# A change to a kernel

A Trainium2 kernel in raw Bass. Each change is traced through the code before it is run; then its result is given, and at the end why.

## The inputs

The reference program's inputs, by name, type and shape:

~~~text
L0_attn_x: float32 [1, 2048, 512]
L0_attn_W_qkv: float32 [512, 1536]
L0_attn_b_qkv: float32 [1536]
L0_attn_W_out: float32 [512, 512]
L0_attn_b_out: float32 [512]
L0_ffn_W1: float32 [2048, 512]
L0_ffn_W2: float32 [512, 2048]
L0_ffn_W3: float32 [2048, 512]
L0_c: float32 [1, 512]
L0_wmod: float32 [512, 3072]
L1_attn_Wq: float32 [512, 512]
L1_attn_bq: float32 [512]
L1_attn_Wk: float32 [512, 512]
L1_attn_bk: float32 [512]
L1_attn_Wv: float32 [512, 512]
L1_attn_bv: float32 [512]
L1_attn_Wo: float32 [512, 512]
L1_attn_bo: float32 [512]
L1_ffn_gate_w: float32 [1408, 512]
L1_ffn_up_w: float32 [1408, 512]
L1_ffn_down_w: float32 [512, 1408]
L1_ffn_gate_s: float32 [1408]
L1_ffn_up_s: float32 [1408]
L1_ffn_down_s: float32 [512]
L1_c: float32 [1, 512]
L1_wmod: float32 [512, 3072]
~~~

## The kernel

This version passes the check below. Parts that the changes do not touch are left out, as marked.

~~~python
from contextlib import ExitStack
import concourse.bass as bass
from concourse import mybir
F32 = mybir.dt.float32
F32R = mybir.dt.float32r
BF16 = mybir.dt.bfloat16
ALU = mybir.AluOpType
ACT = mybir.ActivationFunctionType
AX_X = mybir.AxisListType.X
P = 128
S = 2048
D = 512
# ... lines 13 to 15 left out
KT = D // P
T = S // P
NB = S // 512
# ... lines 19 to 26 left out
def build_program(nc, a, out):
    with ExitStack() as whole:
# ... lines 29 to 31 left out
        def sem(ctx, name):
# ... lines 33 to 35 left out
            if id(ctx) not in held:
                held[id(ctx)] = []
                if ctx is not whole:
# ... lines 39 to 49 left out
        tokens_a = sb(whole, "tokens_a", [P, T, D])
# ... lines 51 to 70 left out
        class Norm:
            def __init__(self, ctx, tag, src, shift, scale, ht_hi, ht_lo, used=None, zbufs=2, alloc=None, z=None, places=(0,) * NB, casts=False, z_of=None, h_of=None, ht_of=None):
# ... lines 73 to 82 left out
                self.z = z if z is not None else None if z_of else alloc(tag + "z", [P, zbufs, TB, D])
# ... lines 84 to 127 left out
            def first_tensor(self, pe):
                for t in range(TB):
                    pe.wait_ge(self.z_ready, t + 1)
                    for k in range(2):
                        last = nc.tensor.transpose(self.turn_bank(k)[:, t * P:(t + 1) * P],
                                                   self.z[:, 0, t, k * P:(k + 1) * P], ident[:])
                        if t == TB - 1:
                            last.then_inc(self.turned, 1)
            def tensor(self, pe, b, first=0, end=KT):
                pe.wait_ge(self.z_ready, TB * (b + 1))
                for k in range(first, end):
                    i = KT * b + k
                    if i >= 2:
                        pe.wait_ge(self.h_ready, i - 1)
                    for t in range(TB):
                        last = nc.tensor.transpose(self.turn_bank(i)[:, t * P:(t + 1) * P],
                                                   self.z_of(b)[:, t, k * P:(k + 1) * P], ident[:])
                    last.then_inc(self.turned, 1)
            def h_scalar(self, act, b):
                def hi(k):
                    i = KT * b + k
                    if self.used and b >= 2 and k == 0:
                        self.used(act, b)
                    act.wait_ge(self.h_ready, i + 1)
                    nc.scalar.copy(self.ht_of(b)[0][:, k, :], self.h_of(b)[:, i % 2, :]).then_inc(self.hi_ready, 1)
                for k in range(KT):
                    i = KT * b + k
                    act.wait_ge(self.turned, i + 1)
                    if i >= 2:
                        act.wait_ge(self.ht_ready, i - 1)
                    nc.scalar.activation(self.h_of(b)[:, i % 2, :], self.turn_bank(i)[:], ACT.Identity,
                                         bias=self.shift[:, k:k + 1],
                                         scale=self.scale[:, k:k + 1]).then_inc(self.h_ready, 1)
                    if k % 2:
                        hi(k - 1)
                        if self.casts:
                            hi(k)
            def split_vector(self, dve, b):
                for k in range(KT):
                    i = KT * b + k
                    if k % 2 and not self.casts:
                        dve.wait_ge(self.h_ready, i + 1)
                        nc.vector.tensor_copy(self.ht_of(b)[0][:, k, :], self.h_of(b)[:, i % 2, :]).then_inc(self.hi_ready, 1)
                    dve.wait_ge(self.hi_ready, i + 1)
                    nc.vector.tensor_tensor(self.ht_of(b)[1][:, k, :], self.h_of(b)[:, i % 2, :],
                                            self.ht_of(b)[0][:, k, :], ALU.subtract).then_inc(self.ht_ready, 1)
        HALF = 6
        def product(dst, lhs, rhs, n, first=True, last=True, before=None, behind=None):
            for i in range(n):
                if before:
                    before(i)
                lh, ll = lhs(i)
                rh, rl = rhs(i)
                nc.tensor.matmul(dst, lh, rh, start=(first and i == 0), stop=False)
                nc.tensor.matmul(dst, lh, rl, start=False, stop=False)
                mm = nc.tensor.matmul(dst, ll, rh, start=False, stop=(last and i == n - 1))
                if behind and i < n - 1:
                    behind(i)
            return mm
        def project_out(ctx, alloc, tag, next_w, bias, src, src_ready, res_ready, there, raw=early_square):
# ... lines 188 to 204 left out
            class Parts:
# ... lines 206 to 244 left out
                def bias_gpsimd(pool, tiles=range(T)):
                    pool.wait_ge(bias_gated, 1)
                    for t in tiles:
                        res_ready(pool, t)
                        nc.gpsimd.tensor_tensor(x[:, t, :], x[:, t, :], bias_row[:], ALU.add).then_inc(xb_ready, 1)
# ... lines 250 to 283 left out
                def tensor(pe, i):
                    pe.wait_ge(c_ready, i + 1)
                    for t in range(2):
                        n = 2 * i + t
                        if n >= 4:
                            pe.wait_ge(x_ready, n - 3)
                        c = slice(P * t, P * t + P)
                        for g in range(G):
                            if n == 0:
                                pe.wait_ge(w_ready, g + 1)
                            mm = product(bank[2 + n % 4][:], lambda _: (c_hi[:, i % 2, g, c], c_lo[:, i % 2, g, c]),
                                         lambda _: (w_hi[:, g, :], w_lo[:, g, :]), 1, first=(g == 0), last=(g == G - 1))
                        mm.then_inc(proj, 1)
# ... lines 297 to 304 left out
        def winograd_forward(alloc, sem_, tag, layer, gate_w, up_w, down_w, hidden, out_p, norm, rows_t, spare, pre,
                             gate_s=None, up_s=None, down_s=None, store=None, next_w=None):
            NCH = hidden // P
            UNITS = 2 * NCH
            mixed = down_s is None
            DOWN_BANKS = 2 if mixed else 3
# ... lines 311 to 327 left out
            if mixed:
# ... lines 329 to 379 left out
            if mixed:
# ... lines 381 to 389 left out
            def segment(u):
                p, ch = divmod(u, NCH)
                s = next(i for i in range(SEGS) if SEG_AT[i] <= ch < SEG_AT[i + 1])
                return SEGS * p + s, ch - SEG_AT[s]
            def chunks_of(q):
                s = q % SEGS
                return range(SEG_AT[s], SEG_AT[s + 1])
            def last_unit(q):
                return NCH * (q // SEGS) + chunks_of(q)[-1]
            def d_before(q):
                return sum(len(chunks_of(i)) for i in range(q))
            def product_bank(u, j):
                return bank[(7 * u + j) % 5]
            def hid_at(q, c, b):
                return c if b == 0 else 2 if c else 3 + q % 2
            def hidden_half(lo, q, c, b):
                at = hid_at(q, c, b)
                if at == 4:
                    return (hid_lo4 if lo else hid_hi4)[:, :]
# ... lines 409 to 423 stand in the diff
                    return []
                if len(chunks_of(q)) == 1:
                    return [(q - 1, t) for t in range(8)]
                return [(q - 1, 4 * c + t) for t in range(4)]
# ... lines 428 to 433 stand in the diff
            class Stage:
                products_done, all_products = mm, 7 * UNITS
                hidden_done, all_hidden = hid_s, 2 * UNITS
                products_taken, taken_34 = taken, taken_count(UNITS, 3)
                added, downed, half_tiles, all_tiles = x_added, down_mm, 8 * SEGS, 16 * SEGS
                def first_sync(sp):
                    sp.wait_ge(out_p.weights_ready, KT)
                    sp.wait_ge(out_p.bias_multiplied, 1)
                    Stage.load_unit(sp, 0)
                def load_unit(sp, u):
                    c = slice(P * (u % NCH), P * (u % NCH) + P)
                    low, high, other = raw(u, 0, 2), raw(u, 5, 6), raw(u, 7, 8)
                    up_rows = tile_rows(up_w)[:, :, c]
                    sp.dma_start(low.rearrange("p s k d -> p (s k) d"), tile_rows(gate_w)[:, :, c]).then_inc(raw_loaded[u % 2], 16)
                    sp.dma_start(other[:, 0, :, :], up_rows[:, 0:2, :]).then_inc(raw_loaded[u % 2], 16)
                    sp.dma_start(high[:, 0, :, :], up_rows[:, 2:4, :]).then_inc(raw_loaded[u % 2], 16)
                def load_down(sp, q):
                    n = len(chunks_of(q))
                    rows = slice(P * chunks_of(q)[0], P * chunks_of(q)[0] + P * n)
                    if q:
                        sp.wait_ge(m_ready if mixed else d_ready, d_before(q))
                    sp.dma_start(raw_d[:, 0:n, :], tile_rows(down_w[rows, :])).then_inc(d_loaded, 16)
                def sync(sp):
                    if not mixed:
# ... lines 458 to 461 left out
                    sp.wait_ge(out_p.multiplied, T)
# ... lines 463 to 466 left out
                    for u in range(UNITS):
                        if u + 2 < UNITS:
                            sp.wait_ge(a_ready, 4 * (u + 1))
                            Stage.load_unit(sp, u + 2)
                        q, c = segment(u)
                        if c == (q == 0) and q + 1 < 2 * SEGS:
                            Stage.load_down(sp, q + 1)
                        if next_w is not None and u == UNITS - 2:
                            sp.wait_ge(a_ready, 4 * (u + 1))
                            sp.dma_start(early_square, tile_rows(next_w)).then_inc(early_loaded, 16)
                        if store is not None and u == NCH + 4:
                            Stage.store_pass(sp, 0)
                    if store is not None:
                        Stage.store_pass(sp, 1)
                        sp.wait_ge(stored, 16 * T)
# ... lines 482 to 521 left out
                def gpsimd(pool):
                    for u in range(UNITS):
                        if u:
                            Stage.weight_lo_gpsimd(pool, u, 3)
                        if u + 1 < UNITS:
# ... lines 527 to 529 left out
                        q, c = segment(u)
# ... lines 531 to 548 left out
                def first_weight_lo_vector(dve):
                    for i, (lo, hi) in enumerate(BATCH):
                        dve.wait_ge(a_hi_s, i + 1)
                        nc.vector.tensor_tensor(a_lo[:, lo:hi, :, :], raw(0, lo, hi), a_hi[:, lo:hi, :, :],
                                                ALU.subtract).then_inc(a_ready, 1)
# ... lines 554 to 569 left out
                def tensor(pe, turn, behind):
                    def gate_up(u, j):
# ... lines 572 to 575 left out
                        elif 2 <= n < 5:
                            pe.wait_ge(out_p.ready, T - 5 + n)
# ... lines 578 to 601 left out
                                lambda i: (hidden_half(0, q, i, t // 4)[:, tc], hidden_half(1, q, i, t // 4)[:, tc]),
                                lambda i: (dh[:, q % 2, i, :], dl[:, q % 2, i, :]), len(chunks_of(q))).then_inc(down_mm, 1)
                    def mix(q, c):
                        n = 2 * q + c
                        pe.wait_ge(m_ready, n + 1)
                        if n == 0:
                            pe.wait_ge(norm.h_ready, KT * NB)
                        else:
                            pe.wait_ge(d_ready, n)
                        nc.tensor.matmul(bank[7][:], hadamard[:], dh[:, q % 2, c, :], start=True, stop=False)
                        nc.tensor.matmul(bank[7][:], hadamard[:], dl[:, q % 2, c, :], start=False, stop=True).then_inc(mix_mm, 1)
                    def gate_up_and_mix(u, j):
                        gate_up(u, j)
                        for q, c in mixes(u, j):
                            mix(q, c)
                    for u in range(UNITS):
                        first, middle, last = place_of(u)
                        for j in range(4):
# ... lines 620 to 639 stand in the diff
                    if u:
                        act.wait_ge(hid_s, half_count(u, 0))
                    nc.scalar.copy(trunk, product_bank(u, 0)[:]).then_inc(copied, 1)
                def scalar(act, last_h, behind):
                    def silu(u, b):
                        act.wait_ge(taken, taken_count(u + 1, 6 if b else 1))
                        value = gate1 if b else gate0
                        nc.scalar.activation(value, value, ACT.Silu, scale=1.0 if mixed else gs[:, u % NCH:u % NCH + 1]).then_inc(silu_s, 1)
                    def hidden_hi(u, b):
                        q, c = segment(u)
                        act.wait_ge(hid_s, half_count(u + 1, b))
                        if b == 0 and q:
                            act.wait_ge(down_mm, 8 * (q - 1) + 4)
                        elif c and q:
                            act.wait_ge(down_mm, 8 * (q - 1) + 8)
                        elif b and q >= 2:
                            act.wait_ge(down_mm, 8 * (q - 2) + 8)
                        if u == 1:
                            act.wait_ge(a_ready, 8)
                        nc.scalar.copy(hidden_half(0, q, c, b), made[b]).then_inc(hid_hi_s, 1)
                    def down_hi(q):
                        for c in range(len(chunks_of(q))):
                            act.wait_ge(d_gated, d_before(q) + c + 1)
                            if c == 0 and q >= 2:
                                act.wait_ge(down_mm, 8 * (q - 1))
                            nc.scalar.copy(dh[:, q % 2, c, :], raw_d[:, c, :]).then_inc(m_hi_s if mixed else d_hi_s, 1)
                    def mixed_hi(q, c):
                        act.wait_ge(mix_mm, 2 * q + c + 1)
                        nc.scalar.copy(dh[:, q % 2, c, :], bank[7][:]).then_inc(d_hi_s, 1)
                    if not mixed:
                        act.wait_ge(scales_loaded, 64)
                    for u in range(UNITS):
# ... lines 672 to 686 stand in the diff
                            for i in range(2):
                                Stage.weight_hi_scalar(act, u + 1, i)
                                if u == NCH - 1:
                                    for j in (2 * i, 2 * i + 1):
                                        Stage.operand_hi_scalar(act, 1, j)
                            Stage.weight_hi_scalar(act, u + 1, 2)
                        if u == NCH - 1:
                            Stage.operand_hi_scalar(act, 1, 4)
# ... lines 695 to 706 stand in the diff
                    silu(UNITS - 1, 1)
                    hidden_hi(UNITS - 1, 1)
                    if behind:
                        behind.first_scalar(act)
                def vector(dve, last_z, behind):
                    def add_gate0(u):
                        dve.wait_ge(mm, made_count(u + 1, 1))
                        dve.wait_ge(copied, u + 1)
                        if u:
                            dve.wait_ge(hid_lo_s if mixed else hid_s, half_count(u, 0))
                        nc.vector.tensor_tensor(gate0, product_bank(u, 1)[:], trunk, ALU.add).then_inc(taken, 1)
                    def add_trunk2(u):
                        dve.wait_ge(mm, made_count(u + 1, 2))
                        dve.wait_ge(taken, taken_count(u + 1, 1))
                        nc.vector.tensor_tensor(trunk, product_bank(u, 2)[:], trunk, ALU.add).then_inc(taken, 1)
                    def add_gate1_part(u):
                        dve.wait_ge(mm, made_count(u + 1, 3))
                        dve.wait_ge(taken, taken_count(u + 1, 2))
                        if u:
                            dve.wait_ge(hid_lo_s if mixed else hid_s, half_count(u, 1))
# ... lines 727 to 742 left out
                    def make_hidden(u, b):
# ... lines 744 to 749 left out
                        if mixed:
# ... lines 751 to 755 left out
                    def hidden_lo(u, b):
                        q, c = segment(u)
# ... lines 758 to 767 left out
                    def down_lo(q):
                        if q == 0:
                            dve.wait_ge(norm.turned, KT * NB)
                        for c in range(len(chunks_of(q))):
                            dve.wait_ge(m_hi_s if mixed else d_hi_s, d_before(q) + c + 1)
                            nc.vector.tensor_tensor(dl[:, q % 2, c, :], raw_d[:, c, :], dh[:, q % 2, c, :],
                                                    ALU.subtract).then_inc(m_ready if mixed else d_ready, 1)
                    def mixed_lo(q, c):
                        dve.wait_ge(d_hi_s, 2 * q + c + 1)
                        nc.vector.tensor_tensor(dl[:, q % 2, c, :], bank[7][:], dh[:, q % 2, c, :],
                                                ALU.subtract).then_inc(d_ready, 1)
                    for u in range(UNITS):
                        first, middle, last = place_of(u)
                        if u:
                            add_gate1(u - 1)
                            make_hidden(u - 1, 1)
                        if u == NCH:
                            Stage.operand_lo_vector(dve, 1, 3)
# ... lines 786 to 797 stand in the diff
                            Stage.operand_lo_vector(dve, 1, 4)
                        for q, t in first:
                            add_x(q, t)
                        add_trunk3(u)
                        add_up1(u)
                        if u == NCH - 1:
                            Stage.operand_lo_vector(dve, 1, 0)
                        if u == NCH:
                            Stage.operand_lo_vector(dve, 1, 5)
                        for q, t in middle:
                            add_x(q, t)
                        if u == NCH - 1:
                            Stage.operand_lo_vector(dve, 1, 1)
                        if u == NCH:
                            Stage.operand_lo_vector(dve, 1, 6)
                        q, c = segment(u)
# ... lines 814 to 830 stand in the diff
                    make_hidden(UNITS - 1, 1)
                    hidden_lo(UNITS - 1, 1)
                    if behind:
                        behind.first_vector(dve)
                    for t in range(8):
                        add_x(2 * SEGS - 1, t)
                def scales_vector(dve):
                    if mixed:
                        dve.wait_ge(scales_loaded, 16)
                        nc.vector.tensor_scalar(drow[:], drow[:], float(hidden) ** -0.5, None, ALU.mult).then_inc(drow_ready, 1)
                    else:
                        dve.wait_ge(scales_loaded, 64)
                        nc.vector.tensor_tensor(drow[:], drow[:], gate[:], ALU.mult).then_inc(drow_ready, 1)
            return Stage
        def projection_and_pairs(out_p, norm, ffn, rows_t, more_tensor, more_vector, used, prepared=1, behind=None):
            def rows_scalar(act, b):
                for k in range(KT):
                    act.wait_ge(norm.turned, KT * b + k + 1)
                    nc.scalar.activation(rows_t[:, k, 512 * b:512 * b + 512], norm.turn_bank(KT * b + k)[:], ACT.Identity,
                                         bias=norm.shift[:, k:k + 1], scale=norm.scale[:, k:k + 1]).then_inc(norm.h_ready, 1)
            def tensor(pe):
                for b in range(NB):
                    for part in range(2):
                        if b + 1 < NB:
                            more_tensor(pe, b + 1, part)
                        out_p.tensor(pe, 2 * b + part)
                    if 0 < b < NB - 1:
                        norm.tensor(pe, b - 1)
                ffn.tensor(pe, lambda b, half: norm.tensor(pe, b, first=2 * half, end=2 * half + 2), behind)
            def scalar(act):
                if prepared > 1:
                    act.wait_ge(out_p.parts_ready, prepared)
                else:
                    out_p.hi_scalar(act, 1)
                for b in range(NB):
                    if b + 1 < NB:
                        out_p.hi_scalar(act, 2 * b + 2)
                    if b:
# ... lines 869 to 877 stand in the diff
                    if b == 2:
                        used(act)
                        rows_scalar(act, 1)
                        for j in (6, 3, 2):
                            ffn.operand_hi_scalar(act, 0, j)
                    if b == NB - 1:
                        ffn.operand_hi_scalar(act, 0, 4)
                        rows_scalar(act, 2)
                        ffn.snapshot_scalar(act, 0)
                        ffn.operand_hi_scalar(act, 0, 5)
                norm.std_scalar(act, NB - 1)
                ffn.scalar(act, lambda: rows_scalar(act, NB - 1), behind)
            def statistics(dve, b):
                dve.wait_ge(out_p.ready, TB * (b + 1))
                norm.stats_vector(dve, b)
            def vector(dve):
                for b in range(NB):
                    if 2 * b + 1 >= prepared:
# ... lines 896 to 898 left out
                    if b + 1 < NB:
                        more_vector(dve, b + 1, 0)
                    if b == NB - 1:
                        ffn.token_sum_vector(dve, 0)
                        ffn.operand_lo_vector(dve, 0, 6)
                        ffn.token_sum_vector(dve, 1)
                        ffn.operand_lo_vector(dve, 0, 3)
                    if b:
                        statistics(dve, b - 1)
                    if b + 1 < NB:
                        more_vector(dve, b + 1, 1)
                    if b == NB - 1:
                        ffn.operand_lo_vector(dve, 0, 2)
                    if b:
                        norm.z_vector(dve, b - 1)
                    if b == NB - 1:
                        ffn.token_sum_vector(dve, 2)
# ... lines 916 to 923 stand in the diff
                dve.wait_ge(out_p.ready, TB * NB - 2)
                norm.half_stats_vector(dve, NB - 1, 0)
                out_p.add_vector(dve, 2 * NB - 1)
                ffn.operand_lo_vector(dve, 0, 4)
                ffn.token_sum_vector(dve, 3)
                dve.wait_ge(out_p.ready, TB * NB)
                norm.stats_vector(dve, NB - 1, halves=(1,))
                ffn.operand_lo_vector(dve, 0, 5)
                ffn.vector(dve, lambda: norm.z_vector(dve, NB - 1), behind)
            return tensor, scalar, vector
        def linear_projections(ctx, alloc, kv, k_sum, before):
            qt = tokens_b[:, :].rearrange("p (g t) -> p g t", g=G)
            ht = [[alloc(f"ht5_{part}{q}", [P, KT, 512], F32R) for part in ("hi", "lo")] for q in range(2)]
            w_hi = alloc("w5_hi", [P, 3, KT, D], F32R)
            w_lo = alloc("w5_lo", [P, 3, KT, D], F32R)
            w_raw = [early_square] + [alloc(f"w5_raw{i}", [P, KT, D])[:] for i in (1, 2)]
            bq = alloc("bq", [P, KT])
# ... lines 941 to 943 left out
            decay_col = alloc("decay_col", [P, T])
# ... lines 945 to 957 left out
            decay_loaded = [sem(ctx, f"decay_loaded{b}") for b in range(NB)]
            proj5 = sem(ctx, "proj5")
            q_relued = sem(ctx, "q_relued")
            read5 = sem(ctx, "read5")
            k_ready = sem(ctx, "k_ready")
            kv_mm = sem(ctx, "kv_mm")
            ones_ready = sem(ctx, "ones5_ready")
            PER = G + 2 * TB
            norm = Norm(ctx, "n3_", lambda b, t: x[:, TB * b + t, :], mod_cols[:, 1, SA, :],
                        mod_cols[:, 1, CA, :], None, None, used=lambda act, b: act.wait_ge(proj5, PER * (b - 1)),
                        zbufs=1, alloc=alloc, casts=True, z_of=lambda b: z if b else first_z,
                        h_of=lambda b: h if b else first_h, ht_of=lambda b: ht[b % 2])
            def block_order(b, item, hooks):
                for m in range(PER):
                    item(b, m)
                    if m in hooks and b + 1 < NB:
                        hooks[m](b + 1)
# ... lines 975 to 989 stand in the diff
                    act.wait_ge(early_loaded, QUERY1)
                    for k in range(KT):
                        nc.scalar.copy(w_hi[:, 0, k, :], w_raw[0][:, k, :]).then_inc(w_hi_ready, 1)
                def first_vector(dve):
                    norm.split_vector(dve, 0)
                def sync(sp):
                    sp.wait_ge(before.downed, before.all_tiles - 8)
                    sp.dma_start(bq[:], a["bq"]).then_inc(small_loaded, 16)
                    sp.dma_start(bk[:], a["bk"].broadcast_to([P, D])).then_inc(small_loaded, 16)
                    sp.dma_start(bv[:], a["bv"].broadcast_to([P, D])).then_inc(small_loaded, 16)
                    sp.dma_start(decay_col[:], a["decay_col"]).then_inc(small_loaded, 16)
                    sp.dma_start(bd_mask[:], a["const"][:, 6 * P:7 * P]).then_inc(small_loaded, 16)
                    sp.dma_start(head_mask[:], a["const"][:, 7 * P:8 * P].rearrange("p (g e) -> p g e", g=G)).then_inc(small_loaded, 16)
                    load_decay(sp, 0)
                    sp.wait_ge(before.products_done, before.all_products)
                    for i in range(1, 3):
                        sp.dma_start(w_raw[i], tile_rows(a["w_qkv1"][i])).then_inc(w_loaded[i], 16)
                    sp.wait_ge(w_ready, KT)
                    load_early_projection(sp, a["w_out1"], 1)
                    for b in range(1, NB):
                        sp.wait_ge(read5, PER * (b - 1) + G)
                        load_decay(sp, b)
                def gpsimd(pool):
                    for k in range(KT):
                        pool.wait_ge(w_hi_ready, k + 1)
# ... lines 1015 to 1019 left out
                def tensor(pe):
                    def kv_step(i):
                        pe.wait_ge(k_ready, i + 1)
                        pe.wait_ge(read5, PER * (i // TB) + G + 2 * (i % TB) + 2)
                        for g in range(G):
                            first = i == 0 and g % 2 == 0
                            mm = nc.tensor.matmul(bank[6 + g // 2][:, (g % 2) * kv_cols:(g % 2 + 1) * kv_cols],
                                                  k_tile[:, i % 2, P * g:P * g + P], v_tile[:, i % 2, g, :],
                                                  start=first, stop=(i == T - 1), skip_group_check=True)
                        mm.then_inc(kv_mm, 1)
                    def item(b, m):
                        n = PER * b + m
                        if n >= 4:
                            pe.wait_ge(read5, n - 3)
                        elif n >= 2:
                            pe.wait_ge(before.added, before.all_tiles)
                        else:
                            pe.wait_ge(before.hidden_done, before.all_hidden)
                        def chunk_ready(k):
                            pe.wait_ge(norm.ht_ready, KT * b + k + 1)
                            if b == 0:
                                pe.wait_ge(w_ready, k + 1)
                        dst = bank[2 + n % 4][:]
                        if m < G:
                            c = slice(P * m, P * m + P)
                            mm = product(dst, lambda k: (w_hi[:, 0, k, c], w_lo[:, 0, k, c]),
                                         lambda k: (norm.ht_of(b)[0][:, k, :], norm.ht_of(b)[1][:, k, :]), KT,
                                         before=chunk_ready if m == 0 else None)
                        else:
                            i = 1 + (m - G) % 2
                            if b == 0 and m < G + 2:
                                pe.wait_ge(w_ready, KT + i)
                            at = P * ((m - G) // 2)
                            c = slice(at, at + P)
                            mm = product(dst, lambda k: (norm.ht_of(b)[0][:, k, c], norm.ht_of(b)[1][:, k, c]),
                                         lambda k: (w_hi[:, i, k, :], w_lo[:, i, k, :]), KT)
                        mm.then_inc(proj5, 1)
                        if m >= G and (m - G) % 2 == 0 and TB * b + (m - G) // 2 >= 1:
                            kv_step(TB * b + (m - G) // 2 - 1)
                    pe.wait_ge(ones_ready, 1)
                    for b in range(NB):
                        block_order(b, item, {HALF - 1: lambda nb: norm.tensor(pe, nb)})
                    kv_step(T - 1)
# ... lines 1063 to 1085 left out
                def vector(dve):
# ... lines 1087 to 1121 left out
                    for b in range(NB):
                        block_order(b, item, {1: lambda nb: norm.stats_vector(dve, nb),
                                              3: lambda nb: norm.z_vector(dve, nb),
                                              HALF - 1: lambda nb: norm.split_vector(dve, nb)})
                    dve.wait_ge(kv_mm, T)
# ... lines 1127 to 1132 left out
        with ExitStack() as ctx:
# ... lines 1134 to 1141 left out
            x0 = sb(mem, "x0", [P, T, D])
# ... lines 1143 to 1210 left out
            tokens_b = sb(whole, "tokens_b", [P, T * D], side="right")
# ... lines 1212 to 1264 left out
            DURING = [range(0)] * (2 * PER + 6) + [range(16 * i // 6, 16 * (i + 1) // 6) for i in range(6)] + \
# ... lines 1266 to 1411 left out
            def qkv_tensor(pe):
# ... lines 1413 to 1440 left out
                def item(b, m):
                    cols = norm.cols(b)
                    n = PER * b + m
                    tiles = DURING[n]
                    def maxima(k):
                        for slot in tiles[k:k + 1]:
# ... lines 1447 to 1458 left out
                    if m < 2 * G:
                        i, c = m // G, slice(P * (m % G), P * (m % G) + P)
                        mm = product(dst, lambda k: (w_hi[:, i, k, c], w_lo[:, i, k, c]),
                                     lambda k: (ht_hi[:, k, cols], ht_lo[:, k, cols]), KT,
                                     before=chunk_ready if m == 0 else None, behind=maxima)
                    else:
                        at = cols.start + P * (m - 2 * G)
                        c = slice(at, at + P)
                        mm = product(dst, lambda k: (ht_hi[:, k, c], ht_lo[:, k, c]),
                                     lambda k: (w_hi[:, 2, k, :], w_lo[:, 2, k, :]), KT, behind=maxima)
# ... lines 1469 to 1474 left out
                norm.first_tensor(pe)
                norm.tensor(pe, 0, first=2)
# ... lines 1477 to 1520 left out
            def qkv_vector(dve):
# ... lines 1522 to 1595 left out
                norm.split_vector(dve, 0)
# ... lines 1597 to 1603 left out
                for b in range(NB):
                    block_order(b, item, modulate, {1: stats, 3: lambda nb: norm.z_vector(dve, nb),
                                                    HALF - 1: lambda nb: norm.split_vector(dve, nb)})
# ... lines 1607 to 1722 left out
            def attend_tensor(pe):
# ... lines 1724 to 1752 left out
                def phase(s, half):
                    tiles = max_of_quad[2 * s + half]
                    for h in range(4):
                        score(s, half, h)
                        for slot in tiles[len(tiles) * h // 4:len(tiles) * (h + 1) // 4]:
# ... lines 1758 to 1834 left out
            def attend_vector(dve):
# ... lines 1836 to 1856 left out
                for s, (n, i) in enumerate(steps):
                    for slot in max_of_quad[2 * s]:
                        max_vector(dve, slot)
                    tiles = max_of_quad[2 * s + 1]
                    for part in range(4):
                        if n and i == 0:
                            finalize(n - 1, part)
                        for slot in tiles[len(tiles) * part // 4:len(tiles) * (part + 1) // 4]:
# ... lines 1865 to 1886 left out
            kv = sb(layer1, "kv", [P, G, P])
            k_sum = sb(layer1, "k_sum", [P, G, 32])
            third_map = {"ht5_hi0": 8, "ht5_lo0": 16, "ht5_hi1": 32, "ht5_lo1": 40, "w5_hi": 64, "w5_lo": 88, "w5_raw1": 112,
                         "n3_z": 112, "w5_raw2": 120, "bk": 48, "bv": 50, "decay_row": 56, "bd_mask": 58, "head_mask": 58.5,
                         "decay_col": 59, "bq": 59.25, "q_relu": 0, "k_biased": 4, "v_tile": 24, "k_tile": 52, "n3_h": 60,
                         "n3_stats": 128.5, "n3_mv": 128.625, "n3_ve": 128.75, "n3_std": 128.875, "n3_rstd": 129}
            linear = linear_projections(ctx, lambda name, shape, dt=F32: place(name, shape, dt, int(third_map[name] * KB)),
                                        kv, k_sum, forward)
            on_tensor, on_scalar, on_vector = projection_and_pairs(out_p, norm2, forward, ctx0, nothing, nothing,
                                                                   lambda act: None, prepared=2, behind=linear)
            with nc.Block() as block:
                @block.sync
                def _(sp):
                    qkv_sync(sp)
                    attend_sync(sp)
                    linear.sync(sp)
                @block.gpsimd
# ... lines 1904 to 1912 stand in the diff
                def _(pe):
                    qkv_tensor(pe)
                    attend_tensor(pe)
                    on_tensor(pe)
                    linear.tensor(pe)
                @block.scalar
                def _(act):
                    qkv_scalar(act)
                    attend_scalar(act)
                    on_scalar(act)
                    linear.scalar(act)
                @block.vector
                def _(dve):
                    qkv_vector(dve)
                    attend_vector(dve)
                    on_vector(dve)
                    linear.vector(dve)
        with layer1 as ffn:
# ... lines 1931 to 1939 left out
            with ExitStack() as ctx:
# ... lines 1941 to 1987 left out
                with nc.Block() as block:
# ... lines 1989 to 1996 left out
                    def _(pool):
# ... lines 1998 to 2002 left out
                        out_p.bias_gpsimd(pool)
# ... lines 2004 to 2047 left out
def _constants():
# ... lines 2049 to 2057 left out
    by_query = np.concatenate([later_key.T, full], 1)
# ... lines 2059 to 2069 left out
def kernel(**inputs):
# ... lines 2071 to 2076 left out
    flat = lambda m: np.asarray(m).reshape(-1, P).T
    row = lambda m: np.asarray(m).reshape(1, -1)
    arrays = {
# ... lines 2080 to 2084 left out
        "w1t": np.asarray(inputs["L0_ffn_W1"]).T, "w3t": np.asarray(inputs["L0_ffn_W3"]).T,
        "w2t": np.asarray(inputs["L0_ffn_W2"]).T,
        "L0_c": flat(inputs["L0_c"]), "L0_wmod": inputs["L0_wmod"], "L1_c": flat(inputs["L1_c"]), "L1_wmod": inputs["L1_wmod"],
        "w_qkv1": np.stack([np.asarray(inputs[f"L1_attn_W{n}"]).T for n in "qkv"]),
        "bq": flat(inputs["L1_attn_bq"]), "bk": row(inputs["L1_attn_bk"]), "bv": row(inputs["L1_attn_bv"]),
        "w_out1": np.asarray(inputs["L1_attn_Wo"]).T, "b_out1": row(inputs["L1_attn_bo"]),
        "gate_wt": np.asarray(inputs["L1_ffn_gate_w"]).T, "up_wt": np.asarray(inputs["L1_ffn_up_w"]).T,
        "down_wt": np.asarray(inputs["L1_ffn_down_w"]).T,
        "gate_s": flat(inputs["L1_ffn_gate_s"]), "up_s": flat(inputs["L1_ffn_up_s"]),
        "down_s": row(inputs["L1_ffn_down_s"]),
        "const": const, "spread": spread, "decay_row": decay.reshape(1, S), "decay_col": decay.reshape(T, P).T,
# ... lines 2096 to 2106 left out
~~~

## The check

Each version is built for the chip and then run in the instruction-level simulator with its race detector on. The run must end, and the outputs must be finite and agree with the reference within bounds. A version can fail by a data race, a semaphore race, a deadlock, NaN or inf, wrong values, a read of memory that it has not written, or a refusal by the build. The simulator fills memory that was never written with NaN and refuses most reads of bytes that still belong to an earlier tile.

## Change 1, to the kernel above

~~~diff
--- before.py
+++ after.py
@@ -409,15 +409,14 @@
                 return (hid_lo if lo else hid_hi)[:, at, :]
             def down_bank(n):
                 return bank[5 + n % DOWN_BANKS]
+            def mixed_segment(u):
+                q, c = segment(u)
+                if not mixed or u < 2:
+                    return None
+                return 0 if u == 2 else q if c else None
             def mixes(u, j):
-                q, c = segment(u)
-                if not mixed or u == 0:
-                    return []
-                if u == 1:
-                    return [(0, 0)] if j == 6 else []
-                if u == 2:
-                    return [(0, 1)] if j == 1 else []
-                return [(q, (j - 3) // 2)] if c and j in (3, 5) else []
+                q = mixed_segment(u)
+                return [] if q is None or j not in (0, 4) else [(q, j // 4)]
             def down_tiles(u):
                 q, c = segment(u)
                 if q == 0:
@@ -428,6 +427,8 @@
             def place_of(u):
                 tiles = down_tiles(u)
                 n = len(tiles)
+                if mixed and u == 2:
+                    return ([], [], tiles)
                 if u == UNITS - 1:
                     return (tiles[:1], tiles[1:2], tiles[2:])
                 return (tiles[:n // 4], tiles[n // 4:3 * n // 4], tiles[3 * n // 4:])
@@ -620,20 +621,22 @@
                             gate_up_and_mix(u, j)
                             if u == 0 and j < 2:
                                 turn(NB - 2, j)
-                            if u == 1 and j in (0, 3):
-                                turn(NB - 1, j // 3)
+                            if u == 1 and j == 0:
+                                turn(NB - 1, 0)
                         for q, t in first:
                             down_(q, t)
                         gate_up_and_mix(u, 4)
                         for q, t in middle:
                             down_(q, t)
                         gate_up_and_mix(u, 5)
+                        if u == 1:
+                            turn(NB - 1, 1)
                         for q, t in last:
                             down_(q, t)
                         gate_up_and_mix(u, 6)
-                    if behind:
-                        behind.first_tensor(pe)
                     for t in range(8):
+                        if behind and t % 4 == 0:
+                            behind.first_tensor(pe, t // 4)
                         down_(2 * SEGS - 1, t)
                 def snapshot_scalar(act, u):
                     act.wait_ge(mm, made_count(u + 1, 0))
@@ -672,15 +675,13 @@
                         if u:
                             silu(u - 1, 1)
                             Stage.snapshot_scalar(act, u)
-                            if mixed and u == 2:
-                                mixed_hi(0, 0)
+                            if mixed_segment(u) is not None:
+                                mixed_hi(mixed_segment(u), 0)
                             hidden_hi(u - 1, 1)
                             Stage.weight_hi_scalar(act, u, 3)
                         if u == NCH:
                             Stage.operand_hi_scalar(act, 1, 6)
                         silu(u, 0)
-                        if mixed and u == 2:
-                            mixed_hi(0, 1)
                         if u == 1:
                             last_h()
                         if u + 1 < UNITS:
@@ -695,12 +696,10 @@
                         q, c = segment(u)
                         if c == (q == 0):
                             down_hi(q)
-                        if mixed and c and q:
-                            mixed_hi(q, 0)
+                        if mixed_segment(u) is not None:
+                            mixed_hi(mixed_segment(u), 1)
                         hidden_hi(u, 0)
-                        if mixed and c and q:
-                            mixed_hi(q, 1)
-                        if behind and u == UNITS - 3:
+                        if behind and u == UNITS - 4:
                             behind.ahead_scalar(act)
                         if u == NCH - 1:
                             Stage.operand_hi_scalar(act, 1, 5)
@@ -786,12 +785,10 @@
                         add_gate0(u)
                         if u:
                             hidden_lo(u - 1, 1)
-                        if mixed and u == 2:
-                            mixed_lo(0, 0)
                         add_trunk2(u)
+                        if mixed_segment(u) is not None:
+                            mixed_lo(mixed_segment(u), 0)
                         add_gate1_part(u)
-                        if mixed and u == 2:
-                            mixed_lo(0, 1)
                         if u == 0:
                             last_z()
                         if u == NCH:
@@ -814,17 +811,16 @@
                         if c == (q == 0):
                             down_lo(q)
                         add_up0(u)
-                        if mixed and c and q:
-                            mixed_lo(q, 0)
+                        if mixed_segment(u) is not None:
+                            mixed_lo(mixed_segment(u), 1)
                         make_hidden(u, 0)
                         for q, t in last:
                             add_x(q, t)
                         hidden_lo(u, 0)
-                        q, c = segment(u)
-                        if mixed and c and q:
-                            mixed_lo(q, 1)
+                        if behind and u == UNITS - 5:
+                            behind.ahead_statistics_vector(dve)
                         if behind and u == UNITS - 3:
-                            behind.ahead_vector(dve)
+                            behind.ahead_z_vector(dve)
                         if u == NCH - 1:
                             Stage.operand_lo_vector(dve, 1, 2)
                     add_gate1(UNITS - 1)
@@ -869,9 +865,10 @@
                         norm.std_scalar(act, b - 1)
                     if b + 1 < NB:
                         out_p.hi_scalar(act, 2 * b + 3)
-                    if b == 1:
+                    if b == (2 if prepared > 1 else 1):
                         for i in range(4):
                             ffn.weight_hi_scalar(act, 0, i)
+                    if b == 1:
                         rows_scalar(act, 0)
                         for j in (0, 1):
                             ffn.operand_hi_scalar(act, 0, j)
@@ -916,8 +913,9 @@
                     out_p.add_vector(dve, 2 * b)
                     if b + 1 < NB:
                         out_p.lo_vector(dve, 2 * b + 2)
+                    if b == (2 if prepared > 1 else 1):
+                        ffn.first_weight_lo_vector(dve)
                     if b == 1:
-                        ffn.first_weight_lo_vector(dve)
                         for j in (0, 1):
                             ffn.operand_lo_vector(dve, 0, j)
                         ffn.scales_vector(dve)
@@ -975,15 +973,17 @@
             def load_decay(sp, b):
                 sp.dma_start(decay_row[:], a["decay_row"][:, 512 * b:512 * b + 512].broadcast_to([P, 512])).then_inc(decay_loaded[b], 16)
             class Stage:
-                def ahead_vector(dve):
+                def ahead_statistics_vector(dve):
                     dve.wait_ge(before.added, before.half_tiles)
                     norm.stats_vector(dve, 0)
+                def ahead_z_vector(dve):
                     norm.z_vector(dve, 0)
                 def ahead_scalar(act):
                     norm.std_scalar(act, 0)
-                def first_tensor(pe):
-                    pe.wait_ge(before.products_taken, before.taken_34)
-                    norm.tensor(pe, 0)
+                def first_tensor(pe, half):
+                    if half == 0:
+                        pe.wait_ge(before.products_taken, before.taken_34)
+                    norm.tensor(pe, 0, first=2 * half, end=2 * half + 2)
                 def first_scalar(act):
                     act.wait_ge(before.products_done, before.all_products)
                     norm.h_scalar(act, 0)
@@ -1904,9 +1904,8 @@
                 def _(pool):
                     qkv_gpsimd(pool)
                     attend_gpsimd(pool)
-                    out_p.bias_gpsimd(pool, range(0, 10))
+                    out_p.bias_gpsimd(pool)
                     forward.weight_sums_gpsimd(pool, 0)
-                    out_p.bias_gpsimd(pool, range(10, T))
                     forward.gpsimd(pool)
                     linear.gpsimd(pool)
                 @block.tensor
~~~

### Trace

1. The hunks, in order.
- `mixed_segment`, `mixes`: both mixes of a segment go to j = 0 and j = 4 of one unit (u = 2 for segment 0, then units with c = 1). Touches bank[7], `dh`, `dl`, `mix_mm`, `d_hi_s`, `d_ready`.
- `place_of`: for mixed u = 2, all down tiles move to the last place.
- PE loop: `turn(NB - 1, 1)` moves from after j = 3 to after j = 5 of u = 1. At the end, `first_tensor(pe, t // 4)` runs at t = 0 and t = 4 of the last eight `down_` calls.
- Scalar: `mixed_hi(.., 0)` after the snapshot, `mixed_hi(.., 1)` after `down_hi`; `ahead_scalar` one unit earlier, at UNITS - 4.
- Vector: `mixed_lo(.., 0)` after `add_trunk2`, `mixed_lo(.., 1)` after `add_up0`; the ahead work splits into statistics at UNITS - 5 and z at UNITS - 3.
- `projection_and_pairs`: weight hi and lo of unit 0 move to b = 2 when `prepared > 1`.
- Linear Stage: `first_tensor` takes a half; the `products_taken` wait stays with half 0.
- Pool: `bias_gpsimd(pool)` covers all 16 tiles before `weight_sums_gpsimd`.

2. Do the new mixes form a cycle at u = 2? PE issues gate_up(2,0), then mix(0,0), which waits `m_ready` >= 1 and `norm.h_ready` >= KT * NB = 16. `down_lo(0)` on Vector at u = 1 gives `m_ready` = 2, and `last_h()` on Scalar at u = 1 gives h_ready = 16. Scalar runs snapshot(2), then mixed_hi(0,0) on `mix_mm` >= 1. Vector runs mixed_lo(0,0) after add_trunk2(2), on `d_hi_s` >= 1. PE meets mix(0,1) after j = 4 and needs `m_ready` >= 2 and `d_ready` >= 1; Vector reaches that point with products up to j = 2 only. No cycle among the printed waits.

3. Is bank[7] safe between mixes? For n > 0, mix waits `d_ready` >= n, so mixed_lo of the previous mix has read the bank, and mixed_lo itself waits for mixed_hi by `d_hi_s`. For q = 1 at u = 3, n = 2 needs `d_ready` >= 2, from mixed_lo(0,1) at u = 2. The Scalar and Vector reads are ordered too, so no bank conflict is seen.

4. Counter order on `d_hi_s`, `d_ready`: (0,0), (0,1) at u = 2; (1,0), (1,1) at u = 3. This matches 2 * q + c + 1. At u = 2, Scalar's down_hi(1) writes `dh[:, 1]`, while mixed_hi(0,1) writes `dh[:, 0, 1]`: different halves, and down_hi counts on `m_hi_s`. At u = 4, down_hi(2) rewrites half 0 after `down_mm` >= 8, meaning all eight tiles of segment 0.

5. Does the later `turn(NB - 1, 1)` block anything? Vector's `down_lo(0)` waits `norm.turned` >= 16, and Scalar's `last_h()` waits for the same turns. PE must pass gate_up(1,4) and (1,5) first. n = 11 uses bank 1, last used by n = 6, read in `add_gate1(0)` at the top of Vector's u = 1. n = 12 uses bank 2, last used by n = 7, which snapshot_scalar(1) copies before `last_h`. The unit 1 weights (`weight_hi_scalar(act, 1, 3)`) are also issued before `last_h`. Inside the turn, i = 14 needs h_ready >= 13, from the first half's rows. It closes on the printed parts; gate_up's own waits are left out.

6. Down tiles of segment 0 at u = 2 now come after j = 5. Vector calls add_x for them in `last`, after mixed_lo(0,1) and make_hidden(2,0). PE's tiles depend on `d_ready` and on bank reuse; add_x(0,0) follows make_hidden(2,0), whose products lie at or before j = 6. If add_up0(2) read product 6, PE would stand in `last` before j = 6. Its product index is left out, so this cannot be decided. The ordinary place_of also puts some tiles in `last` ahead of j = 6, with add_x after make_hidden, but fewer than four.

7. Now the end of the pass. PE runs, for t in range(8): half 0 of the turns at t = 0, `down_` for t = 0..3, half 1 at t = 4, `down_` for t = 4..7. Half 0 is `norm.tensor(pe, 0, first=0, end=2)`, leaving `turned` = 2. Turns i = 2 and 3 are issued only after `down_(2 * SEGS - 1, 3)`.

8. What do these four `down_` calls need? Each writes `down_bank(n)`, `bank[5 + n % DOWN_BANKS]`, with `DOWN_BANKS = 2 if mixed else 3`. Layer 0 has no down scales, so two banks, 5 and 6, are in play. Tile t = 2 reuses the bank of tile t = 0, so it may start only once `add_x(2 * SEGS - 1, 0)` has read it. The wait line lies in left-out lines, but it must exist or the reuse would be unordered. With three banks, tile 3 would need the same add_x.

9. Where does Vector issue that add_x? After the unit loop: `make_hidden`, `hidden_lo`, `behind.first_vector(dve)`, and only then `for t in range(8): add_x(2 * SEGS - 1, t)`. `first_vector` is still `norm.split_vector(dve, 0)`, all four k. The VectorE queue is strict FIFO, so add_x cannot pass it.

10. Can split_vector finish with `turned` = 2? For k = 0 and 1 it waits `hi_ready` >= 1 and 2; Scalar's h_scalar produces both after its k = 1 activation, with `casts=True`. For k = 2 it waits `hi_ready` >= 3. Scalar issues hi(2) after its k = 3 activation, and the k = 2 activation itself waits `turned` >= 3. Only PE's half 1 raises `turned` to 3 and 4.

11. Could another add_x or turn release it? The earlier add_x calls inside the unit loop cover segment q - 1, not 2 * SEGS - 1. Turns 2 and 3 have one issuer, the PE loop. Before the change, `first_tensor` issued all four turns ahead of the first `down_`, so split_vector could finish. The cycle is: PE at tile 2 waits for add_x of tile 0; Vector waits for `hi_ready` 3; Scalar waits for `turned` 3; PE would raise it only after tile 3.

12. Remaining places. Statistics at UNITS - 5 precede std at UNITS - 4 and z at UNITS - 3, so the order is kept; whether their buffers are free that early is in left-out lines. Pool's bias for tiles 10 to 15 now precedes the weight sums. Weight casts at b = 2 on both engines stay before `ffn` starts, and nothing printed at b = 1 needs them.

13. Weighing: the cycle of steps 7 to 11 holds on every schedule, and its only unseen line is a bank-reuse wait without which the kernel would race. The mix rearrangement traces cleanly apart from the open point in step 6, which would also be a hang. The forecast is a deadlock at the end of layer 0's feed-forward, at PE's third of the last eight down tiles.

Verdict before the run: it deadlocks (chance of passing: 4 in 100).

### Result

The version deadlocked.

~~~text
DeadlockException: Deadlock detected!
simulate(): machine quiescent with 39 timeline(s) still parked — deadlock:
  core 0 I-10555: parked on SemWait { wait: SyncWait { sync_type: semaphore, id: 218, ant_name: Some("f0_x_added"), wait_mode: sem_ge_imm, wait_value: Some(121), wait_reg: None }, receive_overhead_ns: 29 }
  core 0 I-14712: parked on SemWait { wait: SyncWait { sync_type: semaphore, id: 247, ant_name: Some("n3_turned"), wait_mode: sem_ge_imm, wait_value: Some(3), wait_reg: None }, receive_overhead_ns: 4 }
  core 0 I-18740: parked on SemWait { wait: SyncWait { sync_type: semaphore, id: 249, ant_name: Some("n3_hi_ready"), wait_mode: sem_ge_imm, wait_value: Some(3), wait_reg: None }, receive_overhead_ns: 7 }
~~~

## Trying a fix

Steps 7 to 11 found it: PE parks on `f0_x_added` 121, the first add of the last segment, Scalar on `n3_turned` 3, Vector on `n3_hi_ready` 3. `first_vector` must split by halves, like `first_tensor`, with four `add_x` calls behind each half.

~~~diff
--- before.py
+++ after.py
@@ -163,6 +163,6 @@
                         if self.casts:
                             hi(k)
-            def split_vector(self, dve, b):
-                for k in range(KT):
+            def split_vector(self, dve, b, first=0, end=KT):
+                for k in range(first, end):
                     i = KT * b + k
                     if k % 2 and not self.casts:
@@ -827,7 +827,7 @@
                     make_hidden(UNITS - 1, 1)
                     hidden_lo(UNITS - 1, 1)
-                    if behind:
-                        behind.first_vector(dve)
                     for t in range(8):
+                        if behind and t % 4 == 0:
+                            behind.first_vector(dve, t // 4)
                         add_x(2 * SEGS - 1, t)
                 def scales_vector(dve):
@@ -991,6 +991,6 @@
                     for k in range(KT):
                         nc.scalar.copy(w_hi[:, 0, k, :], w_raw[0][:, k, :]).then_inc(w_hi_ready, 1)
-                def first_vector(dve):
-                    norm.split_vector(dve, 0)
+                def first_vector(dve, half):
+                    norm.split_vector(dve, 0, first=2 * half, end=2 * half + 2)
                 def sync(sp):
                     sp.wait_ge(before.downed, before.all_tiles - 8)
~~~

Vector's first half needs only `turned` 2. Its adds of tiles 0 to 3 then free both down banks, so PE reaches turns 2 and 3, and the second half follows. Counts and the order of the splits stay the same. The remaining risk is a fault hidden behind the hang: the earlier statistics and their buffers, or the linear stage. The wait that parked lies past the rearranged mixes, so a pass is likely. Chance of passing: 86 in 100.

The patched version passed the check.

The run confirms that the cycle is gone, and the check found no second fault behind it; it was not run on a chip. The patch cures the fault and keeps all of change 1. It gives up the second half of the split ahead of the first four adds. "`first_vector` must split by halves" is too strong: the whole split placed between `add_x` of tiles 3 and 4 also breaks the cycle. Calling 121 the first add of the last segment takes SEGS as 8, from left-out lines.

## Why change 1 failed

The rule comes from the code: each engine runs its stream in order, so work placed behind an unmet semaphore wait cannot supply what that wait needs. The old kernel was protected because all four turns preceded the first `down_`, so Vector's whole split could end before PE needed any add of the last segment. These waits have no other source, so a chip would hang too; not run there.

The trace in hindsight. The forecast was right, and steps 7 to 11 decided it. Step 8 inferred the bank-reuse wait from left-out lines. The message confirms a wait on `f0_x_added`, though 121 alone, with SEGS as 8, fits tile 2 with two banks or tile 3 with three. The doubt in step 6 about the tiles ahead of j = 6 at u = 2 is settled: the failing run got past it to the last segment, and the patched version keeps that order. The buffer doubt in step 12 is settled for the simulator by the patched version, which keeps the earlier statistics.

To carry over. When one engine's block of producing work is split and interleaved with work that waits on a second engine, check where the second engine's consumer of that block stands: no part of it may precede work that the producer needs before issuing that part. Follow each wait of the consumer back to its producer, not only the first: here `hi_ready` 1 and 2 are met, and `hi_ready` 3 closes the cycle.
